# A change to a kernel

A Trainium2 kernel in raw Bass. Each change is traced through the code before it is run; then its result is given, and at the end why.

## The inputs

From the reference program:

~~~python
kernel_name = 'mk_adj_preln_d2_adj_r2_13f6dd'
~~~

The reference program's inputs, by name, type and shape:

~~~text
x: float32 [2048, 512]
adj: float32 [2048, 2048]
L0_gnn_adj_scaling_factor: float32 []
L0_gnn_weight: float32 [512, 512]
L0_gnn_wgt_alpha: float32 []
L0_gnn_act_alpha: float32 []
L0_gnn_act_alpha2: float32 []
~~~

## The kernel

This version passes the check below.

~~~python
import numpy as np
import concourse.bass as bass
from concourse import mybir
from contextlib import ExitStack
P = 128
N = 2048
D = 512
T = N // P
KD = D // P
W = N // 2
B = W // P
UNITS = 2 * T
PAIR = 2 * N
RING = 4
AHEAD = 12
ACT_LEVELS = 2 ** 4 - 1
WGT_LEVELS = 2 ** 3 - 1
SA = 256.0
SG = 256.0
SZ = 32.0
GROUPS = (0, 2, 4, 6, 10, 12, T)
LATE_GROUPS = (0, 13, T)
LATE_SUMS = (0, 1, 2, 3)
EPS = 1e-5
def gnn_kernel(nc, x, adj, adj_scale, weight, wgt_alpha, act_alpha, act_alpha2, out):
    f32, f16, i16 = mybir.dt.float32, mybir.dt.float16, mybir.dt.int16
    ALU, ACT, AXIS = mybir.AluOpType, mybir.ActivationFunctionType, mybir.AxisListType
    ds = bass.ds
    ctx = ExitStack()
    with ctx:
        def sb(name, cols, dt=f32):
            return ctx.enter_context(nc.sbuf_tensor(name, [P, cols], dt))
        def pb(name, cols, dt=f32):
            return ctx.enter_context(nc.psum_tensor(name, [P, cols], dt))
        def sem(name):
            return ctx.enter_context(nc.semaphore(name))
        at = sb("at", T * PAIR, f16)
        feat = sb("feat", T * D)
        featp = feat[:, :].bitcast(f16)
        small = sb("small", T * D, f16)
        a_in = sb("a_in", 4 * W)
        zp = a_in[:, :].bitcast(f16)
        split = sb("split", 2 * 2 * W, f16)
        splitf = split[:, :].bitcast(f32)
        tmp = sb("tmp", 2 * D)
        ident = sb("ident", P, f16)
        ident32 = sb("ident32", P)
        mean_of = sb("mean_of", P)
        scal = sb("scal", 4)
        rec = sb("rec", 4)
        cst = sb("cst", 8)
        c_act, c_sup, c_out, c_wgt = cst[:, 0:1], cst[:, 1:2], cst[:, 2:3], cst[:, 3:4]
        b_wgt = cst[:, 4:5]
        st = sb("st", 8 * 6)
        mv = sb("mv", T * 2)
        mv3 = mv[:, :].rearrange("p (t two) -> p t two", two=2)
        pause = sb("pause", 1)
        var = sb("var", 2 * T)
        inv = sb("inv", 2 * T)
        nt1 = sb("nt1", 2 * T)
        nt2 = sb("nt2", 2 * T)
        rowsum = sb("rowsum", UNITS)
        mask = sb("mask", T)
        rd = sb("rd", T)
        shift = sb("shift", T)
        cz = sb("cz", T)
        wstat = sb("wstat", 4)
        colp = sb("colp", UNITS * B)
        late_shift = sb("late_shift", T)
        cols = sb("cols", T)
        def late(tile, off, cols, dt):
            v = at[:, tile * PAIR + off:tile * PAIR + off + cols * (2 if dt == f32 else 1)]
            return v.bitcast(f32) if dt == f32 else v
        w_raw = late(14, 0, KD * D, f32)
        w_num = late(13, 0, KD * D, f16)
        w_int = late(13, 2048, KD * D, f16)
        xq = [late(12, 1024 * k, 2 * D, f16) for k in range(2)]
        sq = [late(11, 1024 * k, 2 * D, f16) for k in range(2)]
        hT = [late(10, 1024 * k, 2 * D, f16) for k in range(2)]
        ps_a = pb("ps_a", 2 * D)
        ps_b = pb("ps_b", 2 * D)
        ps_p = pb("ps_p", 2 * D)
        ps_h = pb("ps_h", D)
        ps_m = pb("ps_m", D)
        BANK = [ps_a[:, 0:D], ps_a[:, D:2 * D], ps_b[:, 0:D], ps_b[:, D:2 * D], ps_h[:, :], ps_m[:, :],
                ps_p[:, 0:D], ps_p[:, D:2 * D]]
        def turn_bank(u):
            return ps_p if u < 2 else ps_b if u % 2 == 0 else ps_a
        def turn_before(u):
            return 0 if u in (0, 2) else u - 1 if u > 3 else 1 if u == 1 else 0
        hT_ps_bank = [ps_h[:, :].bitcast(f16), ps_m[:, :].bitcast(f16)]
        def sup_banks(m):
            return ps_b if m % 2 == 0 else ps_a
        def l0_bank(r):
            if r >= 14:
                return (ps_h, ps_m)[r - 14][:, :]
            return ps_p[:, (r % 2) * D:(r % 2 + 1) * D]
        scal_in = sem("scal_in")
        w_in = [sem("w_in0"), sem("w_in1")]
        x_in = [sem(f"x_in{n}") for n in range(T // 2)]
        a_arr = [sem(f"a_arr{k}") for k in range(AHEAD)]
        s_pre = [sem(f"s_pre{k}") for k in range(2)]
        s_arr = [sem(f"s_arr{k}") for k in range(4)]
        x1_stored = [sem(f"x1_stored{t}") for t in range(T)]
        x1_back = [sem(f"x1_back{k}") for k in range(4)]
        out_stored = sem("out_stored")
        consts = sem("consts")
        chain = sem("chain")
        var_ready = sem("var_ready")
        sd_ready = sem("sd_ready")
        wst_ready = sem("wst_ready")
        wst_ps = sem("wst_ps")
        w_scaled = sem("w_scaled")
        w_ready = sem("w_ready")
        c_wgt_ready = sem("c_wgt_ready")
        shift_ready = sem("shift_ready")
        xn_ready = sem("xn_ready")
        hT_ps = sem("hT_ps")
        hT_ready = sem("hT_ready")
        sup_ps = sem("sup_ps")
        sup_out = sem("sup_out")
        sq_ready = sem("sq_ready")
        turned = sem("turned")
        rs_done = sem("rs_done")
        athi = sem("athi")
        atlo = sem("atlo")
        prod_done = sem("prod_done")
        x1_ready = sem("x1_ready")
        gt_ready = sem("gt_ready")
        ghi = sem("ghi")
        late_ready = sem("late_ready")
        g_ready = sem("g_ready")
        sum_ready = sem("sum_ready")
        shi = sem("shi")
        slo = sem("slo")
        half_used = sem("half_used")
        z_ps = sem("z_ps")
        zhi = sem("zhi")
        z_ready = sem("z_ready")
        y_done = sem("y_done")
        y_out = sem("y_out")
        block = ctx.enter_context(nc.Block())
        x_tiles = x.rearrange("(t p) d -> p t d", p=P)
        out_tiles = out.rearrange("(t p) d -> p t d", p=P)
        feat3 = feat[:, :].rearrange("p (t d) -> p t d", d=D)
        at4 = at[:, :].rearrange("p (r two i) -> p r two i", two=2, i=N)
        def unit_in(u):
            if RING <= u < AHEAD:
                return late((9, 8, 7, 15)[(u - RING) // 2], u % 2 * 2 * W, W, f32)
            return a_in[:, (u % RING) * W:(u % RING + 1) * W]
        def before(u):
            return u - AHEAD if u < AHEAD + RING else u - RING
        def sum_in(v):
            if v == 0:
                return splitf[:, W:2 * W]
            if v == 1:
                return tmp[:, :]
            k = (v - 2) % 4
            return a_in[:, k * W:(k + 1) * W]
        def sum_arrival(v):
            return s_pre[v] if v < 2 else s_arr[(v - 2) % 4]
        def sum_arrivals(v):
            return 16 if v < 2 else 16 * ((v - 2) // 4 + 1)
        def used(v):
            return v - v // T + 1
        def part(k, lo):
            return split[:, (2 * k + lo) * W:(2 * k + lo + 1) * W]
        def at_half(r, lo, h):
            return at[:, r * PAIR + lo * N + h * W:r * PAIR + lo * N + (h + 1) * W]
        def at_block(r, lo, j):
            return at[:, ds(r * PAIR + lo * N + j * P, P)]
        def at_across(h, lo, j):
            return at4[:, B * h:B * (h + 1), lo, j * P:(j + 1) * P]
        def g_part(t, lo):
            return featp[:, ds(t * 2 * D + lo * D, D)]
        def z_part(j, lo):
            if j < B:
                return small[:, (2 * j + lo) * D:(2 * j + lo + 1) * D]
            return zp[:, (2 * (j - B) + lo) * D:(2 * (j - B) + lo + 1) * D]
        def arr_sem(u):
            return a_arr[u] if u < AHEAD else a_arr[u % RING]
        TURNS = {r: [2 * r + 4, 2 * r + 5] for r in range(4, T - 2)}
        TURNS.update({1: [4, 5, 6], 2: [7, 8], 3: [9, 10, 11]})
        def arrivals(u):
            return 16 if u < AHEAD else 16 * ((u - AHEAD) // RING + 2)
        @block.sync
        def _(sp):
            def load_x(n):
                sp.dma_start(feat3[:, 2 * n:2 * n + 2, :], x_tiles[:, 2 * n:2 * n + 2, :]).then_inc(x_in[n], 16)
            def rows(u):
                sp.dma_start(unit_in(u), adj[(u // 2) * P:(u // 2 + 1) * P, (u % 2) * W:(u % 2 + 1) * W])\
                  .then_inc(arr_sem(u), 16)
            def rows_again(u):
                sp.wait_ge(turned, before(u) + 1)
                sp.wait_ge(rs_done, before(u) + 1)
                rows(u)
            def store_x1(t):
                sp.wait_ge(x1_ready, t + 1)
                sp.dma_start(out_tiles[:, t:t + 1, :], feat3[:, t:t + 1, :]).then_inc(x1_stored[t], 16)
            def sums(v):
                h, j = v // T, v % T
                sp.dma_start(sum_in(v), adj[j * P:(j + 1) * P, h * W:(h + 1) * W]).then_inc(sum_arrival(v), 16)
            for h in range(2):
                sp.dma_start(w_raw[:, 2 * h * D:2 * (h + 1) * D].rearrange("p (k d) -> p k d", d=D),
                             weight.rearrange("(k p) d -> p k d", p=P)[:, 2 * h:2 * h + 2, :]).then_inc(w_in[h], 16)
            for n in range(4):
                load_x(n)
            rows(0)
            rows(1)
            for n in range(4, T // 2):
                load_x(n)
            for u in range(2, AHEAD):
                rows(u)
            sums(0)
            sums(1)
            for u in range(AHEAD, UNITS):
                rows_again(u)
                if u % 2 and u >= 13:
                    store_x1((u - 13) // 2)
            store_x1(10)
            for v in range(2, 6):
                sp.wait_ge(turned, UNITS - 6 + v + 1)
                sp.wait_ge(rs_done, UNITS - 6 + v + 1)
                sums(v)
            store_x1(11)
            store_x1(12)
            for v in range(6, UNITS):
                if v in (6, 7, 8):
                    store_x1(v + 7)
                sp.wait_ge(slo, v - 3)
                sums(v)
            sp.wait_ge(z_ps, 2 * B)
            for k in range(4):
                for t in range(4 * k, 4 * k + 4):
                    sp.wait_ge(x1_stored[t], 16)
                sp.dma_start(feat3[:, 4 * k:4 * k + 4, :], out_tiles[:, 4 * k:4 * k + 4, :]).then_inc(x1_back[k], 16)
            for t in range(T):
                sp.wait_ge(y_out, t + 1)
                sp.dma_start(out_tiles[:, t:t + 1, :], feat3[:, t:t + 1, :]).then_inc(out_stored, 16)
            sp.wait_ge(out_stored, 16 * T)
        @block.gpsimd
        def _(pool):
            nc.gpsimd.memset(mean_of[:, :], 1.0 / P).then_inc(consts, 1)
            nc.gpsimd.memset(ident32[:, :], 0.0).then_inc(consts, 1)
            pool.wait_ge(consts, 2)
            nc.gpsimd.affine_select(out=ident32[:, :], in_=ident32[:, :], compare_op=ALU.not_equal, fill=1.0,
                                    base=0, pattern=[[-1, P]], channel_multiplier=1).then_inc(consts, 1)
            pool.wait_ge(consts, 3)
            nc.gpsimd.tensor_copy(ident[:, :], ident32[:, :]).then_inc(consts, 1)
            def scale_weights(h):
                pool.wait_ge(c_wgt_ready, 1)
                nc.gpsimd.tensor_scalar(w_num[:, 2 * h * D:2 * (h + 1) * D].bitcast(i16),
                                        w_raw[:, 2 * h * D:2 * (h + 1) * D], c_wgt, b_wgt, ALU.mult, ALU.add)\
                  .then_inc(w_scaled, 1)
            scale_weights(0)
            scale_weights(1)
        @block.scalar
        def _(act):
            for n, v in ((2, act_alpha), (1, wgt_alpha), (3, act_alpha2), (0, adj_scale)):
                act.dma_start(scal[:, n:n + 1], v.partition_broadcast(P)).then_inc(scal_in, 16)
            def root(n, a, b):
                act.wait_ge(var_ready, n)
                nc.scalar.activation(nt1[:, a:b], var[:, a:b], ACT.Sqrt).then_inc(sd_ready, 1)
            def group_root(g):
                root(g + 1, GROUPS[g] + (g > 0), GROUPS[g + 1] + 1)
            def late_sqrt(g):
                root(len(GROUPS) + g, 0 if g == 0 else T + LATE_GROUPS[g], T + LATE_GROUPS[g + 1])
            def row_sum(u):
                act.wait_ge(arr_sem(u), arrivals(u))
                act.wait_ge(turned, u + 1)
                nc.scalar.activation(unit_in(u), unit_in(u), ACT.Copy, accum_out=rowsum[:, u:u + 1]).then_inc(rs_done, 1)
            def hi_turned(u):
                act.wait_ge(turned, u + 1)
                nc.scalar.activation(at_half(u // 2, 0, u % 2), turn_bank(u)[:, :], ACT.Copy, scale=SA)\
                  .then_inc(athi, 1)
            def normalise(n):
                if 2 * n in GROUPS:
                    act.wait_ge(shift_ready, GROUPS.index(2 * n) + 1)
                if n >= 2:
                    act.wait_ge(hT_ps, n - 1)
                for t in (2 * n, 2 * n + 1):
                    last = nc.scalar.activation(xq[n % 2][:, (t % 2) * D:(t % 2 + 1) * D].bitcast(i16),
                                                feat[:, t * D:(t + 1) * D],
                                                ACT.Relu, bias=shift[:, t:t + 1], scale=rd[:, t:t + 1])
                last.then_inc(xn_ready, 1)
            def scale_support(m):
                act.wait_ge(sup_ps, m + 1)
                if m >= 2:
                    act.wait_ge(sq_ready, m - 1)
                nc.scalar.activation(sq[m % 2].bitcast(i16), sup_banks(m)[:, :], ACT.Relu, scale=c_sup)\
                  .then_inc(sup_out, 1)
            def g_tile(t):
                act.wait_ge(late_ready, 1 + (t >= LATE_GROUPS[1]))
                if t >= 2:
                    act.wait_ge(g_ready, t - 1)
                else:
                    act.wait_ge(slo, 2)
                nc.scalar.activation(tmp[:, (t % 2) * D:(t % 2 + 1) * D], feat[:, t * D:(t + 1) * D], ACT.Relu,
                                     bias=late_shift[:, t:t + 1], scale=rd[:, t:t + 1]).then_inc(gt_ready, 1)
            def g_hi(t):
                act.wait_ge(x1_stored[t], 16)
                act.wait_ge(gt_ready, t + 1)
                nc.scalar.activation(g_part(t, 0), tmp[:, (t % 2) * D:(t % 2 + 1) * D], ACT.Copy).then_inc(ghi, 1)
            def sum_hi(v):
                act.wait_ge(sum_ready, v + 1)
                if v >= 2 and (v - 2) % T == T - 1:
                    act.wait_ge(z_ps, B * ((v - 2) // T + 1))
                elif v >= 2:
                    act.wait_ge(half_used, used(v - 2))
                nc.scalar.activation(part(v % 2, 0), sum_in(v), ACT.Copy).then_inc(shi, 1)
            def z_hi(t):
                act.wait_ge(z_ps, t + 1)
                nc.scalar.activation(z_part(t, 0), BANK[t % B], ACT.Copy, scale=cz[:, t:t + 1]).then_inc(zhi, 1)
            group_root(0)
            normalise(0)
            group_root(1)
            normalise(1)
            scale_support(0)
            group_root(2)
            hi_turned(0)
            normalise(2)
            scale_support(1)
            hi_turned(1)
            group_root(3)
            normalise(3)
            scale_support(2)
            normalise(4)
            group_root(4)
            scale_support(3)
            normalise(5)
            scale_support(4)
            group_root(5)
            normalise(6)
            scale_support(5)
            normalise(7)
            scale_support(6)
            scale_support(7)
            hi_turned(2)
            hi_turned(3)
            for u in range(4, UNITS):
                hi_turned(u)
                if u < 8:
                    row_sum(2 * u - 8)
                    row_sum(2 * u - 7)
                else:
                    row_sum(u)
                if u == 22:
                    sum_hi(0)
                if u == 26:
                    sum_hi(1)
            late_sqrt(0)
            g_tile(0)
            g_hi(0)
            g_tile(1)
            g_hi(1)
            late_sqrt(1)
            for v in range(2, T):
                g_tile(v)
                sum_hi(v)
                g_hi(v)
            sum_hi(T)
            for t in range(B - 1):
                z_hi(t)
            sum_hi(T + 1)
            z_hi(B - 1)
            for v in range(T + 2, UNITS):
                sum_hi(v)
            for t in range(B, T):
                z_hi(t)
        @block.vector
        def _(dve):
            count = [0]
            def link(ins, fill=None):
                ins.then_inc(chain, 1)
                count[0] += 1
                if fill:
                    fill()
                dve.wait_ge(chain, count[0])
            def rsqrt(n, s, fill=()):
                fill = list(fill) + [None] * (4 - len(fill))
                dve.wait_ge(sd_ready, n)
                link(nc.vector.reciprocal(s(inv), s(nt1)), fill[0])
                link(nc.vector.tensor_tensor(s(nt2), s(inv), s(inv), ALU.mult), fill[1])
                link(nc.vector.tensor_tensor(s(nt2), s(nt2), s(var), ALU.mult), fill[2])
                link(nc.vector.tensor_scalar(s(nt2), s(nt2), -0.5, 1.5, ALU.mult, ALU.add), fill[3])
            def stats(t):
                return st[:, 24 + 6 * (t % 4):30 + 6 * (t % 4)]
            def bn(t):
                if t % 2 == 0:
                    dve.wait_ge(x_in[t // 2], 16)
                return nc.vector.bn_stats(stats(t), feat[:, t * D:(t + 1) * D])
            def aggr(n, fill=None):
                for t in (2 * n, 2 * n + 1):
                    last = nc.vector.bn_aggr(mv[:, 2 * t:2 * t + 2], stats(t))
                link(last, fill)
            def group_var(a, b):
                nc.vector.tensor_scalar(var[:, a + 1:b + 1], mv3[:, a:b, 1], EPS, None, ALU.add).then_inc(var_ready, 1)
            def group_scale(n, fill=()):
                a, b = GROUPS[n], GROUPS[n + 1]
                skip = 1 if a else 0
                fill = list(fill) + [None] * (5 - len(fill))
                rsqrt(n + 1, lambda t: t[:, a + skip:b + 1], fill[:4])
                link(nc.vector.scalar_tensor_tensor(rd[:, a:b], inv[:, a + 1:b + 1], c_act, nt2[:, a + 1:b + 1],
                                                    ALU.mult, ALU.mult), fill[4])
                nc.vector.scalar_tensor_tensor(shift[:, a:b], mv3[:, a:b, 0], -1.0, rd[:, a:b],
                                               ALU.mult, ALU.mult).then_inc(shift_ready, 1)
            def clamp_rows(m):
                dve.wait_ge(hT_ps, m + 1)
                if m >= 2:
                    dve.wait_ge(sup_ps, m - 1)
                nc.vector.tensor_scalar(hT[m % 2], hT_ps_bank[m % 2].bitcast(i16), float(ACT_LEVELS), None, ALU.min)\
                  .then_inc(hT_ready, 1)
            def clamp_support(m):
                dve.wait_ge(sup_out, m + 1)
                nc.vector.tensor_scalar(small[:, 2 * m * D:2 * (m + 1) * D], sq[m % 2].bitcast(i16), float(ACT_LEVELS),
                                        None, ALU.min).then_inc(sq_ready, 1)
            def clamp_weights(h):
                dve.wait_ge(w_scaled, h + 1)
                nc.vector.tensor_scalar(w_int[:, 2 * h * D:2 * (h + 1) * D],
                                        w_num[:, 2 * h * D:2 * (h + 1) * D].bitcast(i16),
                                        float(WGT_LEVELS), float(-WGT_LEVELS), ALU.min, ALU.max).then_inc(w_ready, 1)
            def column_sum(u):
                dve.wait_ge(athi, u + 1)
                nc.vector.tensor_reduce(colp[:, u * B:(u + 1) * B],
                                        turn_bank(u)[:, :].rearrange("p (b i) -> p b i", i=P), AXIS.X, ALU.add)
            def column_sum_late(u):
                both = at4[:, u // 2, :, (u % 2) * W:(u % 2 + 1) * W].rearrange("p two (b i) -> p b two i", i=P)
                return nc.vector.tensor_reduce(colp[:, u * B:(u + 1) * B], both, AXIS.XY, ALU.add)
            def lo_turned(u):
                dve.wait_ge(athi, u + 1)
                nc.vector.scalar_tensor_tensor(at_half(u // 2, 1, u % 2), turn_bank(u)[:, :], SA,
                                               at_half(u // 2, 0, u % 2), ALU.mult, ALU.subtract).then_inc(atlo, 1)
            for k in range(KD):
                if k % 2 == 0:
                    dve.wait_ge(w_in[k // 2], 16)
                last = nc.vector.bn_stats(st[:, 6 * k:6 * k + 6], w_raw[:, k * D:(k + 1) * D])
            link(last)
            nc.vector.bn_aggr(wstat[:, 0:2], st[:, 0:6 * KD]).then_inc(wst_ready, 1)
            bn(0)
            dve.wait_ge(wst_ready, 1)
            dve.wait_ge(wst_ps, 1)
            link(nc.vector.tensor_tensor(wstat[:, 2:3], wstat[:, 0:1], ps_m[:, 0:1], ALU.subtract))
            nc.vector.scalar_tensor_tensor(wstat[:, 3:4], wstat[:, 2:3], wstat[:, 2:3], wstat[:, 1:2],
                                           ALU.mult, ALU.add).then_inc(wst_ready, 1)
            link(bn(1))
            aggr(0)
            dve.wait_ge(scal_in, 64)
            nc.vector.reciprocal(rec[:, :], scal[:, :])
            dve.wait_ge(wst_ps, 2)
            nc.vector.tensor_scalar(var[:, 0:1], ps_m[:, 1:2], float(D * D) / float(D * D - 1), None, ALU.mult)
            group_var(GROUPS[0], GROUPS[1])
            def scales():
                nc.vector.tensor_scalar(c_act, rec[:, 2:3], float(ACT_LEVELS), None, ALU.mult)
                nc.vector.tensor_scalar(c_sup, scal[:, 2:3], scal[:, 1:2], 1.0 / WGT_LEVELS, ALU.mult, ALU.mult)
            def more_scales():
                nc.vector.tensor_scalar(c_out, rec[:, 0:1], scal[:, 0:1], scal[:, 3:4], ALU.mult, ALU.mult)
            def weights_scale():
                link(nc.vector.tensor_tensor(inv[:, 0:1], inv[:, 0:1], nt2[:, 0:1], ALU.mult))
                link(nc.vector.tensor_scalar(c_wgt, inv[:, 0:1], rec[:, 1:2], float(WGT_LEVELS), ALU.mult, ALU.mult))
                nc.vector.tensor_scalar(b_wgt, ps_m[:, 0:1], c_wgt, -1.0, ALU.mult, ALU.mult).then_inc(c_wgt_ready, 1)
            def last_scales():
                nc.vector.tensor_scalar(c_sup, c_sup, rec[:, 3:4], None, ALU.mult)
                nc.vector.tensor_scalar(c_out, c_out, 1.0 / (ACT_LEVELS * SA), None, ALU.mult)
            group_scale(0, [scales, more_scales])
            weights_scale()
            last_scales()
            bn(2)
            link(bn(3))
            aggr(1)
            group_var(GROUPS[1], GROUPS[2])
            bn(4)
            clamp_rows(0)
            group_scale(1)
            clamp_weights(0)
            clamp_weights(1)
            link(bn(5))
            aggr(2)
            group_var(GROUPS[2], GROUPS[3])
            clamp_rows(1)
            bn(6)
            group_scale(2)
            link(bn(7), lambda: clamp_support(0))
            aggr(3, lambda: bn(8))
            lo_turned(0)
            link(bn(9))
            aggr(4)
            group_var(GROUPS[3], GROUPS[4])
            clamp_rows(2)
            clamp_support(1)
            bn(10)
            group_scale(3)
            lo_turned(1)
            link(bn(11))
            aggr(5)
            group_var(GROUPS[4], GROUPS[5])
            clamp_rows(3)
            clamp_support(2)
            bn(12)
            group_scale(4)
            bn(13)
            link(bn(14), lambda: clamp_rows(4))
            aggr(6, lambda: clamp_support(3))
            link(bn(15))
            aggr(7)
            group_var(GROUPS[5], GROUPS[6])
            clamp_rows(5)
            group_scale(5)
            clamp_support(4)
            clamp_rows(6)
            clamp_support(5)
            clamp_rows(7)
            clamp_support(6)
            clamp_support(7)
            lo_turned(2)
            lo_turned(3)
            def x1_tile(r):
                dve.wait_ge(prod_done, r + 1)
                xr = feat[:, r * D:(r + 1) * D]
                nc.vector.scalar_tensor_tensor(xr, l0_bank(r), c_out, xr, ALU.mult, ALU.add).then_inc(x1_ready, 1)
                dve.wait_ge(x1_ready, r + 1)
                link(nc.vector.bn_stats(stats(r), xr))
                nc.vector.bn_aggr(mv[:, 2 * r:2 * r + 2], stats(r))
            def turned_out(u):
                column_sum(u)
                lo_turned(u)
            def late_var(g):
                a, b = LATE_GROUPS[g], LATE_GROUPS[g + 1]
                link(nc.vector.memset(pause[:, :], 0.0))
                nc.vector.tensor_scalar(var[:, T + a:T + b], mv3[:, a:b, 1], EPS, None, ALU.add).then_inc(var_ready, 1)
            def late_scale(g):
                a, b = LATE_GROUPS[g], LATE_GROUPS[g + 1]
                first = 0 if g == 0 else T + a
                rsqrt(len(GROUPS) + g, lambda t: t[:, first:T + b])
                link(nc.vector.tensor_tensor(inv[:, first:T + b], inv[:, first:T + b], nt2[:, first:T + b], ALU.mult))
                if g == 0:
                    link(nc.vector.tensor_tensor(inv[:, 0:T], inv[:, 0:T], mask[:, :], ALU.mult))
                    nc.vector.tensor_scalar(cz[:, :], inv[:, 0:T], 0.5 * SZ / (SA * SG), None, ALU.mult)
                link(nc.vector.scalar_tensor_tensor(rd[:, a:b], inv[:, T + a:T + b], SG, inv[:, a:b],
                                                    ALU.mult, ALU.mult))
                nc.vector.scalar_tensor_tensor(late_shift[:, a:b], mv3[:, a:b, 0], -1.0, rd[:, a:b],
                                               ALU.mult, ALU.mult).then_inc(late_ready, 1)
            def g_low(t):
                dve.wait_ge(ghi, t + 1)
                nc.vector.tensor_tensor(g_part(t, 1), tmp[:, (t % 2) * D:(t % 2 + 1) * D], g_part(t, 0),
                                        ALU.subtract).then_inc(g_ready, 1)
            def sum_unit(v):
                h, j = v // T, v % T
                u = sum_in(v)
                u3 = u.rearrange("p (t i) -> p t i", i=P)
                dve.wait_ge(sum_arrival(v), sum_arrivals(v))
                link(nc.vector.scalar_tensor_tensor(u3, u3, SA, at_across(h, 0, j), ALU.mult, ALU.add))
                last = nc.vector.tensor_tensor(u3, u3, at_across(h, 1, j), ALU.add)
                if j // B == h:
                    link(last)
                    diag = u[:, (j % B) * P:(j % B + 1) * P]
                    last = nc.vector.scalar_tensor_tensor(diag, ident[:, :], 2 * SA, diag, ALU.mult, ALU.add)
                last.then_inc(sum_ready, 1)
            def sum_lo(v):
                dve.wait_ge(shi, v + 1)
                nc.vector.tensor_tensor(part(v % 2, 1), sum_in(v), part(v % 2, 0), ALU.subtract).then_inc(slo, 1)
            def z_lo(t):
                dve.wait_ge(zhi, t + 1)
                nc.vector.scalar_tensor_tensor(z_part(t, 1), BANK[t % B], cz[:, t:t + 1], z_part(t, 0),
                                               ALU.mult, ALU.subtract).then_inc(z_ready, 1)
            for r in range(1, 14):
                now = TURNS[r]
                turned_out(now[0])
                x1_tile(r - 1)
                for u in now[1:]:
                    turned_out(u)
                if r - 4 in LATE_SUMS:
                    column_sum_late(r - 4)
                if r == 8:
                    sum_unit(0)
                if r == 9:
                    sum_lo(0)
                if r == 10:
                    sum_unit(1)
                if r == 11:
                    sum_lo(1)
            a, b = LATE_SUMS[0] * B, (LATE_SUMS[-1] + 1) * B
            link(nc.vector.memset(pause[:, :], 0.0))
            link(nc.vector.tensor_scalar(colp[:, a:b], colp[:, a:b], 1.0 / SA, None, ALU.mult))
            nc.vector.tensor_reduce(cols[:, :], colp[:, :].rearrange("p (r t) -> p t r", t=T), AXIS.X, ALU.add)
            rs3 = rowsum[:, :].rearrange("p (t two) -> p t two", two=2)
            dve.wait_ge(rs_done, UNITS)
            link(nc.vector.tensor_tensor(nt2[:, 0:T], rs3[:, :, 0], rs3[:, :, 1], ALU.add))
            link(nc.vector.tensor_tensor(nt2[:, 0:T], nt2[:, 0:T], cols[:, :], ALU.add))
            link(nc.vector.tensor_scalar(nt2[:, 0:T], nt2[:, 0:T], 0.5, 1.0, ALU.mult, ALU.add))
            link(nc.vector.tensor_scalar(mask[:, :], nt2[:, 0:T], 0.0, None, ALU.is_gt))
            nc.vector.tensor_scalar(var[:, 0:T], nt2[:, 0:T], 1e-30, None, ALU.max)
            late_var(0)
            late_scale(0)
            x1_tile(13)
            g_low(0)
            sum_unit(2)
            g_low(1)
            x1_tile(14)
            sum_unit(3)
            x1_tile(15)
            late_var(1)
            late_scale(1)
            sum_lo(2)
            g_low(2)
            for v in range(3, T):
                if v + 1 < T:
                    sum_unit(v + 1)
                sum_lo(v)
                g_low(v)
            sum_unit(T)
            sum_unit(T + 1)
            sum_lo(T)
            for t in range(B - 1):
                z_lo(t)
            sum_lo(T + 1)
            z_lo(B - 1)
            sum_unit(T + 2)
            for v in range(T + 2, UNITS):
                if v + 1 < UNITS:
                    sum_unit(v + 1)
                sum_lo(v)
            for t in range(B, T):
                z_lo(t)
            for t in range(T):
                dve.wait_ge(y_done, t + 1)
                dve.wait_ge(x1_back[t // 4], 16)
                xr = feat[:, t * D:(t + 1) * D]
                nc.vector.scalar_tensor_tensor(xr, BANK[t % 2], 1.0 / (SA * SZ), xr, ALU.mult, ALU.add)\
                  .then_inc(y_out, 1)
        @block.tensor
        def _(pe):
            pe.wait_ge(consts, 4)
            for n, col in enumerate((0, 3)):
                pe.wait_ge(wst_ready, n + 1)
                nc.tensor.matmul(ps_m[:, n:n + 1], mean_of[:, :], wstat[:, col:col + 1], start=True, stop=True)\
                  .then_inc(wst_ps, 1)
            def keep_warm(products):
                for _ in range(products):
                    nc.tensor.matmul(ps_a[:, D:D + P], mean_of[:, :], mean_of[:, :], start=True, stop=True)
            def support(m):
                pe.wait_ge(hT_ready, m + 1)
                if m >= 2:
                    pe.wait_ge(sup_out, m - 1)
                for t in range(2):
                    for k in range(KD):
                        last = nc.tensor.matmul(sup_banks(m)[:, t * D:(t + 1) * D],
                                                hT[m % 2][:, (t * KD + k) * P:(t * KD + k + 1) * P],
                                                w_int[:, k * D:(k + 1) * D], start=(k == 0), stop=(k == KD - 1))
                last.then_inc(sup_ps, 1)
            def transpose_rows(n):
                pe.wait_ge(xn_ready, n + 1)
                if n == 1:
                    pe.wait_ge(c_wgt_ready, 1)
                if n >= 2:
                    pe.wait_ge(hT_ready, n - 1)
                for k in range(2 * KD):
                    last = nc.tensor.transpose(hT_ps_bank[n % 2][:, k * P:(k + 1) * P], xq[n % 2][:, k * P:(k + 1) * P],
                                               ident[:, :])
                last.then_inc(hT_ps, 1)
            def turn(u):
                pe.wait_ge(arr_sem(u), arrivals(u))
                if turn_before(u):
                    pe.wait_ge(atlo, turn_before(u))
                if u in (2, 3):
                    pe.wait_ge(sup_out, T // 2 - 3 + u)
                for k in range(B):
                    last = nc.tensor.transpose(turn_bank(u)[:, k * P:(k + 1) * P], unit_in(u)[:, k * P:(k + 1) * P],
                                               ident32[:, :])
                last.then_inc(turned, 1)
            def layer0(r, js):
                if js[0] == 0:
                    if 2 <= r < 14:
                        pe.wait_ge(x1_ready, r - 1)
                    pe.wait_ge(atlo, 2 * r + 2)
                for j in js:
                    if r == 0 and j % 2 == 0:
                        pe.wait_ge(sq_ready, j // 2 + 1)
                    for lo in range(2):
                        last = nc.tensor.matmul(l0_bank(r), at_block(r, lo, j), small[:, j * D:(j + 1) * D],
                                                start=(j == 0 and lo == 0), stop=(j == T - 1 and lo == 1))
                if js[-1] == T - 1:
                    last.then_inc(prod_done, 1)
            keep_warm(12)
            transpose_rows(0)
            keep_warm(4)
            pe.wait_ge(w_ready, 2)
            support(0)
            keep_warm(2)
            transpose_rows(1)
            turn(0)
            support(1)
            turn(1)
            transpose_rows(2)
            support(2)
            transpose_rows(3)
            layer0(0, [0, 1])
            support(3)
            transpose_rows(4)
            layer0(0, [2, 3])
            support(4)
            transpose_rows(5)
            layer0(0, [4, 5])
            support(5)
            transpose_rows(6)
            layer0(0, [6, 7])
            support(6)
            transpose_rows(7)
            support(7)
            layer0(0, [8, 9])
            turn(2)
            layer0(0, [10, 11])
            turn(3)
            layer0(0, [12, 13, 14, 15])
            for r in range(1, 14):
                now = TURNS[r]
                turn(now[0])
                layer0(r, list(range(0, 4)))
                turn(now[1])
                layer0(r, list(range(4, 10)))
                if len(now) > 2:
                    turn(now[2])
                layer0(r, list(range(10, T)))
            layer0(14, list(range(T)))
            layer0(15, list(range(T)))
            def second(h, first, k, j, v):
                pe.wait_ge(slo, v + 1)
                if h == 0:
                    pe.wait_ge(g_ready, j + 1)
                for t in (0, 1, 2, 3, 6, 7, 4, 5) if first and h == 0 else range(B):
                    if first:
                        if h == 0:
                            if t == 0:
                                pe.wait_ge(atlo, UNITS)
                            if t >= 4:
                                pe.wait_ge(x1_ready, (15, 16, 13, 14)[t - 4])
                        else:
                            pe.wait_ge(z_ready, t + 1)
                    for lo, g_lo in ((0, 0), (0, 1), (1, 0)):
                        last = nc.tensor.matmul(BANK[t], part(k, lo)[:, t * P:(t + 1) * P], g_part(j, g_lo),
                                                start=(first and lo + g_lo == 0), stop=False)
                last.then_inc(half_used, 1)
            def second_last(h, k, j, v):
                pe.wait_ge(slo, v + 1)
                if h == 0:
                    pe.wait_ge(g_ready, j + 1)
                for t in range(B):
                    for lo, g_lo in ((0, 0), (0, 1), (1, 0)):
                        last = nc.tensor.matmul(BANK[t], part(k, lo)[:, t * P:(t + 1) * P], g_part(j, g_lo),
                                                start=False, stop=(lo == 1))
                    last.then_inc(z_ps, 1)
            def sweep(h):
                v = T * h
                second(h, True, 0, 0, v)
                second(h, False, 1, 1, v + 1)
                with pe.Fori(1, T // 2 - 1) as c:
                    for k in range(2):
                        second(h, False, k, 2 * c + k, v + 2 * c + k)
                second(h, False, 0, T - 2, v + T - 2)
                second_last(h, 1, T - 1, v + T - 1)
            sweep(0)
            sweep(1)
            def third(c, n, first):
                t = 2 * c + n
                if first:
                    pe.wait_ge(z_ready, B + n + 1)
                else:
                    pe.wait_ge(y_out, t - 1)
                for j in range(T):
                    if first and j >= B:
                        pe.wait_ge(z_ready, j + 1)
                    for lo, z_lo in ((0, 0), (0, 1), (1, 0)):
                        last = nc.tensor.matmul(BANK[n], at_block(t, lo, j), z_part(j, z_lo),
                                                start=(j == 0 and lo + z_lo == 0), stop=(j == T - 1 and lo == 1))
                last.then_inc(y_done, 1)
            third(0, 0, True)
            third(0, 1, True)
            with pe.Fori(1, T // 2) as c:
                for n in range(2):
                    third(c, n, False)
_INS = ["x", "adj", "L0_gnn_adj_scaling_factor", "L0_gnn_weight", "L0_gnn_wgt_alpha", "L0_gnn_act_alpha",
        "L0_gnn_act_alpha2"]
def kernel(**inputs):
    import concourse.bacc as bacc
    from concourse.bass_utils import run_bass_kernel_spmd
    nc = bacc.Bacc("TRN2", target_bir_lowering=False, num_devices=1)
    arrays, args = {}, []
    for name in _INS:
        a = np.ascontiguousarray(inputs[name])
        if a.ndim == 0:
            a = a.reshape(1)
        arrays[f"in_{name}"] = a
        args.append(nc.dram_tensor(f"in_{name}", a.shape, mybir.dt.from_np(a.dtype), kind="ExternalInput").ap())
    args.append(nc.dram_tensor("out_0", (N, D), mybir.dt.float32, kind="ExternalOutput").ap())
    gnn_kernel(nc, *args)
    r = run_bass_kernel_spmd(nc, [arrays], core_ids=[0])
    return r.results[0]["out_0"]
~~~

## The check

Each version is built for the chip and then run in the instruction-level simulator with its race detector on. The run must end, and the outputs must be finite and agree with the reference within bounds. A version can fail by a data race, a semaphore race, a deadlock, NaN or inf, wrong values, a read of memory that it has not written, or a refusal by the build. The simulator fills memory that was never written with NaN and refuses most reads of bytes that still belong to an earlier tile.

## Change 1, to the kernel above

~~~diff
--- before.py
+++ after.py
@@ -18,7 +18,7 @@
 SA = 256.0
 SG = 256.0
 SZ = 32.0
-GROUPS = (0, 2, 4, 6, 10, 12, T)
+GROUPS = (0, 2, 4, 8, 12, T)
 LATE_GROUPS = (0, 13, T)
 LATE_SUMS = (0, 1, 2, 3)
 EPS = 1e-5
@@ -46,10 +46,11 @@
         ident = sb("ident", P, f16)
         ident32 = sb("ident32", P)
         mean_of = sb("mean_of", P)
+        scal_row = sb("scal_row", 4)
         scal = sb("scal", 4)
         rec = sb("rec", 4)
         cst = sb("cst", 8)
-        c_act, c_sup, c_out, c_wgt = cst[:, 0:1], cst[:, 1:2], cst[:, 2:3], cst[:, 3:4]
+        k_act, c_sup, c_out, k_wgt = cst[:, 0:1], cst[:, 1:2], cst[:, 2:3], cst[:, 3:4]
         b_wgt = cst[:, 4:5]
         st = sb("st", 8 * 6)
         mv = sb("mv", T * 2)
@@ -57,6 +58,7 @@
         pause = sb("pause", 1)
         var = sb("var", 2 * T)
         inv = sb("inv", 2 * T)
+        c_wgt = inv[:, 0:1]
         nt1 = sb("nt1", 2 * T)
         nt2 = sb("nt2", 2 * T)
         rowsum = sb("rowsum", UNITS)
@@ -96,6 +98,7 @@
                 return (ps_h, ps_m)[r - 14][:, :]
             return ps_p[:, (r % 2) * D:(r % 2 + 1) * D]
         scal_in = sem("scal_in")
+        scal_ps = sem("scal_ps")
         w_in = [sem("w_in0"), sem("w_in1")]
         x_in = [sem(f"x_in{n}") for n in range(T // 2)]
         a_arr = [sem(f"a_arr{k}") for k in range(AHEAD)]
@@ -203,11 +206,11 @@
             for h in range(2):
                 sp.dma_start(w_raw[:, 2 * h * D:2 * (h + 1) * D].rearrange("p (k d) -> p k d", d=D),
                              weight.rearrange("(k p) d -> p k d", p=P)[:, 2 * h:2 * h + 2, :]).then_inc(w_in[h], 16)
-            for n in range(4):
+            for n in range(2):
                 load_x(n)
             rows(0)
             rows(1)
-            for n in range(4, T // 2):
+            for n in range(2, T // 2):
                 load_x(n)
             for u in range(2, AHEAD):
                 rows(u)
@@ -240,24 +243,22 @@
             sp.wait_ge(out_stored, 16 * T)
         @block.gpsimd
         def _(pool):
+            nc.gpsimd.memset(scal_row[:, :], 0.0).then_inc(consts, 1)
             nc.gpsimd.memset(mean_of[:, :], 1.0 / P).then_inc(consts, 1)
             nc.gpsimd.memset(ident32[:, :], 0.0).then_inc(consts, 1)
-            pool.wait_ge(consts, 2)
+            pool.wait_ge(consts, 3)
             nc.gpsimd.affine_select(out=ident32[:, :], in_=ident32[:, :], compare_op=ALU.not_equal, fill=1.0,
                                     base=0, pattern=[[-1, P]], channel_multiplier=1).then_inc(consts, 1)
-            pool.wait_ge(consts, 3)
+            pool.wait_ge(consts, 4)
             nc.gpsimd.tensor_copy(ident[:, :], ident32[:, :]).then_inc(consts, 1)
-            def scale_weights(h):
-                pool.wait_ge(c_wgt_ready, 1)
-                nc.gpsimd.tensor_scalar(w_num[:, 2 * h * D:2 * (h + 1) * D].bitcast(i16),
-                                        w_raw[:, 2 * h * D:2 * (h + 1) * D], c_wgt, b_wgt, ALU.mult, ALU.add)\
-                  .then_inc(w_scaled, 1)
-            scale_weights(0)
-            scale_weights(1)
+            pool.wait_ge(c_wgt_ready, 1)
+            nc.gpsimd.tensor_scalar(w_num[:, 0:2 * D].bitcast(i16), w_raw[:, 0:2 * D], c_wgt, b_wgt, ALU.mult, ALU.add)\
+              .then_inc(w_scaled, 1)
         @block.scalar
         def _(act):
+            act.wait_ge(consts, 1)
             for n, v in ((2, act_alpha), (1, wgt_alpha), (3, act_alpha2), (0, adj_scale)):
-                act.dma_start(scal[:, n:n + 1], v.partition_broadcast(P)).then_inc(scal_in, 16)
+                act.dma_start(scal_row[0:1, n:n + 1], v.partition_broadcast(1)).then_inc(scal_in, 16)
             def root(n, a, b):
                 act.wait_ge(var_ready, n)
                 nc.scalar.activation(nt1[:, a:b], var[:, a:b], ACT.Sqrt).then_inc(sd_ready, 1)
@@ -281,7 +282,7 @@
                 for t in (2 * n, 2 * n + 1):
                     last = nc.scalar.activation(xq[n % 2][:, (t % 2) * D:(t % 2 + 1) * D].bitcast(i16),
                                                 feat[:, t * D:(t + 1) * D],
-                                                ACT.Relu, bias=shift[:, t:t + 1], scale=rd[:, t:t + 1])
+                                                ACT.Relu, bias=shift[:, t:t + 1], scale=inv[:, t + 1:t + 2])
                 last.then_inc(xn_ready, 1)
             def scale_support(m):
                 act.wait_ge(sup_ps, m + 1)
@@ -314,27 +315,25 @@
             group_root(0)
             normalise(0)
             group_root(1)
+            scale_support(0)
             normalise(1)
-            scale_support(0)
+            hi_turned(0)
             group_root(2)
-            hi_turned(0)
+            hi_turned(1)
             normalise(2)
+            normalise(3)
             scale_support(1)
-            hi_turned(1)
+            scale_support(2)
             group_root(3)
-            normalise(3)
-            scale_support(2)
+            scale_support(3)
             normalise(4)
+            normalise(5)
             group_root(4)
-            scale_support(3)
-            normalise(5)
+            normalise(6)
             scale_support(4)
-            group_root(5)
-            normalise(6)
-            scale_support(5)
             normalise(7)
-            scale_support(6)
-            scale_support(7)
+            for m in range(5, T // 2):
+                scale_support(m)
             hi_turned(2)
             hi_turned(3)
             for u in range(4, UNITS):
@@ -394,15 +393,16 @@
                     last = nc.vector.bn_aggr(mv[:, 2 * t:2 * t + 2], stats(t))
                 link(last, fill)
             def group_var(a, b):
-                nc.vector.tensor_scalar(var[:, a + 1:b + 1], mv3[:, a:b, 1], EPS, None, ALU.add).then_inc(var_ready, 1)
-            def group_scale(n, fill=()):
+                nc.vector.tensor_scalar(var[:, a + 1:b + 1], mv3[:, a:b, 1], EPS, k_act, ALU.add, ALU.mult).then_inc(var_ready, 1)
+            def group_scale(n):
                 a, b = GROUPS[n], GROUPS[n + 1]
-                skip = 1 if a else 0
-                fill = list(fill) + [None] * (5 - len(fill))
-                rsqrt(n + 1, lambda t: t[:, a + skip:b + 1], fill[:4])
-                link(nc.vector.scalar_tensor_tensor(rd[:, a:b], inv[:, a + 1:b + 1], c_act, nt2[:, a + 1:b + 1],
-                                                    ALU.mult, ALU.mult), fill[4])
-                nc.vector.scalar_tensor_tensor(shift[:, a:b], mv3[:, a:b, 0], -1.0, rd[:, a:b],
+                c = slice(a + (1 if a else 0), b + 1)
+                dve.wait_ge(sd_ready, n + 1)
+                link(nc.vector.reciprocal(inv[:, c], nt1[:, c]))
+                link(nc.vector.tensor_tensor(nt2[:, c], inv[:, c], var[:, c], ALU.mult))
+                link(nc.vector.tensor_tensor(nt2[:, c], nt2[:, c], nt1[:, c], ALU.add))
+                link(nc.vector.reciprocal(inv[:, c], nt2[:, c]))
+                nc.vector.scalar_tensor_tensor(shift[:, a:b], mv3[:, a:b, 0], -1.0, inv[:, a + 1:b + 1],
                                                ALU.mult, ALU.mult).then_inc(shift_ready, 1)
             def clamp_rows(m):
                 dve.wait_ge(hT_ps, m + 1)
@@ -414,8 +414,12 @@
                 dve.wait_ge(sup_out, m + 1)
                 nc.vector.tensor_scalar(small[:, 2 * m * D:2 * (m + 1) * D], sq[m % 2].bitcast(i16), float(ACT_LEVELS),
                                         None, ALU.min).then_inc(sq_ready, 1)
+            def scale_weights(h):
+                link(nc.vector.tensor_scalar(w_num[:, 2 * h * D:2 * (h + 1) * D].bitcast(i16),
+                                             w_raw[:, 2 * h * D:2 * (h + 1) * D], c_wgt, b_wgt, ALU.mult, ALU.add))
             def clamp_weights(h):
-                dve.wait_ge(w_scaled, h + 1)
+                if h == 0:
+                    dve.wait_ge(w_scaled, 1)
                 nc.vector.tensor_scalar(w_int[:, 2 * h * D:2 * (h + 1) * D],
                                         w_num[:, 2 * h * D:2 * (h + 1) * D].bitcast(i16),
                                         float(WGT_LEVELS), float(-WGT_LEVELS), ALU.min, ALU.max).then_inc(w_ready, 1)
@@ -430,6 +434,15 @@
                 dve.wait_ge(athi, u + 1)
                 nc.vector.scalar_tensor_tensor(at_half(u // 2, 1, u % 2), turn_bank(u)[:, :], SA,
                                                at_half(u // 2, 0, u % 2), ALU.mult, ALU.subtract).then_inc(atlo, 1)
+            dve.wait_ge(scal_ps, 1)
+            link(nc.vector.tensor_scalar(scal[:, :], ps_m[:, 2:6], float(P), None, ALU.mult))
+            nc.vector.reciprocal(rec[:, :], scal[:, :])
+            nc.vector.tensor_scalar(k_act, scal[:, 2:3], scal[:, 2:3], 0.25 / ACT_LEVELS ** 2, ALU.mult, ALU.mult)
+            link(nc.vector.tensor_scalar(k_wgt, scal[:, 1:2], scal[:, 1:2], 0.25 / WGT_LEVELS ** 2, ALU.mult, ALU.mult))
+            nc.vector.tensor_scalar(c_sup, scal[:, 2:3], scal[:, 1:2], 1.0 / WGT_LEVELS, ALU.mult, ALU.mult)
+            link(nc.vector.tensor_scalar(c_out, rec[:, 0:1], scal[:, 0:1], scal[:, 3:4], ALU.mult, ALU.mult))
+            nc.vector.tensor_scalar(c_sup, c_sup, rec[:, 3:4], None, ALU.mult)
+            nc.vector.tensor_scalar(c_out, c_out, 1.0 / (ACT_LEVELS * SA), None, ALU.mult)
             for k in range(KD):
                 if k % 2 == 0:
                     dve.wait_ge(w_in[k // 2], 16)
@@ -444,67 +457,55 @@
                                            ALU.mult, ALU.add).then_inc(wst_ready, 1)
             link(bn(1))
             aggr(0)
-            dve.wait_ge(scal_in, 64)
-            nc.vector.reciprocal(rec[:, :], scal[:, :])
             dve.wait_ge(wst_ps, 2)
-            nc.vector.tensor_scalar(var[:, 0:1], ps_m[:, 1:2], float(D * D) / float(D * D - 1), None, ALU.mult)
-            group_var(GROUPS[0], GROUPS[1])
-            def scales():
-                nc.vector.tensor_scalar(c_act, rec[:, 2:3], float(ACT_LEVELS), None, ALU.mult)
-                nc.vector.tensor_scalar(c_sup, scal[:, 2:3], scal[:, 1:2], 1.0 / WGT_LEVELS, ALU.mult, ALU.mult)
-            def more_scales():
-                nc.vector.tensor_scalar(c_out, rec[:, 0:1], scal[:, 0:1], scal[:, 3:4], ALU.mult, ALU.mult)
-            def weights_scale():
-                link(nc.vector.tensor_tensor(inv[:, 0:1], inv[:, 0:1], nt2[:, 0:1], ALU.mult))
-                link(nc.vector.tensor_scalar(c_wgt, inv[:, 0:1], rec[:, 1:2], float(WGT_LEVELS), ALU.mult, ALU.mult))
-                nc.vector.tensor_scalar(b_wgt, ps_m[:, 0:1], c_wgt, -1.0, ALU.mult, ALU.mult).then_inc(c_wgt_ready, 1)
-            def last_scales():
-                nc.vector.tensor_scalar(c_sup, c_sup, rec[:, 3:4], None, ALU.mult)
-                nc.vector.tensor_scalar(c_out, c_out, 1.0 / (ACT_LEVELS * SA), None, ALU.mult)
-            group_scale(0, [scales, more_scales])
-            weights_scale()
-            last_scales()
+            nc.vector.tensor_scalar(var[:, 0:1], ps_m[:, 1:2], float(D * D) / float(D * D - 1), k_wgt, ALU.mult, ALU.mult)
+            group_var(0, GROUPS[1])
+            group_scale(0)
+            link(nc.vector.tensor_scalar(b_wgt, ps_m[:, 0:1], c_wgt, -1.0, ALU.mult, ALU.mult))
+            nc.vector.memset(pause[:, :], 0.0).then_inc(c_wgt_ready, 1)
+            scale_weights(1)
             bn(2)
+            clamp_weights(1)
+            clamp_weights(0)
+            clamp_rows(0)
             link(bn(3))
             aggr(1)
             group_var(GROUPS[1], GROUPS[2])
             bn(4)
-            clamp_rows(0)
             group_scale(1)
-            clamp_weights(0)
-            clamp_weights(1)
-            link(bn(5))
+            bn(5)
+            bn(6)
+            link(bn(7))
             aggr(2)
+            aggr(3)
             group_var(GROUPS[2], GROUPS[3])
             clamp_rows(1)
-            bn(6)
             group_scale(2)
-            link(bn(7), lambda: clamp_support(0))
-            aggr(3, lambda: bn(8))
+            clamp_support(0)
+            bn(8)
+            bn(9)
+            clamp_rows(2)
             lo_turned(0)
-            link(bn(9))
+            clamp_rows(3)
+            bn(10)
+            link(bn(11))
             aggr(4)
+            aggr(5)
             group_var(GROUPS[3], GROUPS[4])
-            clamp_rows(2)
             clamp_support(1)
-            bn(10)
             group_scale(3)
+            clamp_support(2)
+            for t in range(12, 15):
+                bn(t)
+            link(bn(15))
+            aggr(6)
+            aggr(7)
+            group_var(GROUPS[4], GROUPS[5])
+            clamp_rows(4)
+            group_scale(4)
+            clamp_rows(5)
+            clamp_support(3)
             lo_turned(1)
-            link(bn(11))
-            aggr(5)
-            group_var(GROUPS[4], GROUPS[5])
-            clamp_rows(3)
-            clamp_support(2)
-            bn(12)
-            group_scale(4)
-            bn(13)
-            link(bn(14), lambda: clamp_rows(4))
-            aggr(6, lambda: clamp_support(3))
-            link(bn(15))
-            aggr(7)
-            group_var(GROUPS[5], GROUPS[6])
-            clamp_rows(5)
-            group_scale(5)
             clamp_support(4)
             clamp_rows(6)
             clamp_support(5)
@@ -629,7 +630,9 @@
                   .then_inc(y_out, 1)
         @block.tensor
         def _(pe):
-            pe.wait_ge(consts, 4)
+            pe.wait_ge(consts, 5)
+            pe.wait_ge(scal_in, 64)
+            nc.tensor.matmul(ps_m[:, 2:6], mean_of[:, :], scal_row[:, :], start=True, stop=True).then_inc(scal_ps, 1)
             for n, col in enumerate((0, 3)):
                 pe.wait_ge(wst_ready, n + 1)
                 nc.tensor.matmul(ps_m[:, n:n + 1], mean_of[:, :], wstat[:, col:col + 1], start=True, stop=True)\
@@ -671,6 +674,8 @@
                 if js[0] == 0:
                     if 2 <= r < 14:
                         pe.wait_ge(x1_ready, r - 1)
+                    pe.wait_ge(atlo, 2 * r + 1)
+                if js[0] <= B <= js[-1]:
                     pe.wait_ge(atlo, 2 * r + 2)
                 for j in js:
                     if r == 0 and j % 2 == 0:
@@ -680,31 +685,30 @@
                                                 start=(j == 0 and lo == 0), stop=(j == T - 1 and lo == 1))
                 if js[-1] == T - 1:
                     last.then_inc(prod_done, 1)
-            keep_warm(12)
+            keep_warm(16)
             transpose_rows(0)
-            keep_warm(4)
+            keep_warm(5)
             pe.wait_ge(w_ready, 2)
             support(0)
-            keep_warm(2)
+            turn(0)
+            turn(1)
             transpose_rows(1)
-            turn(0)
             support(1)
-            turn(1)
             transpose_rows(2)
+            transpose_rows(3)
             support(2)
-            transpose_rows(3)
+            support(3)
             layer0(0, [0, 1])
-            support(3)
+            layer0(0, [2, 3])
             transpose_rows(4)
-            layer0(0, [2, 3])
+            transpose_rows(5)
             support(4)
-            transpose_rows(5)
             layer0(0, [4, 5])
             support(5)
+            layer0(0, [6, 7])
             transpose_rows(6)
-            layer0(0, [6, 7])
+            transpose_rows(7)
             support(6)
-            transpose_rows(7)
             support(7)
             layer0(0, [8, 9])
             turn(2)
~~~

### Trace

1. The diff, hunk by hunk.
- `GROUPS` becomes `(0, 2, 4, 8, 12, T)`, so there are five groups and `len(GROUPS)` is 6.
- New `scal_row` [P, 4]; `c_act` and `c_wgt` in `cst` become `k_act` and `k_wgt`; `c_wgt` is now `inv[:, 0:1]`.
- New semaphore `scal_ps`.
- SP loads two `x` pairs before `rows(0)` instead of four.
- Pool adds a memset of `scal_row`, shifts its `consts` waits by one, and scales only weight half 0.
- ACT waits `consts` 1 and loads the four scalars into row 0 of `scal_row`.
- `normalise` takes its scale from `inv[:, t + 1:t + 2]`; the ACT order changes.
- `group_var` and `group_scale` use a new Newton form. DVE scales weight half 1. The scalar set-up moves to the front and reads `ps_m[:, 2:6]`. The DVE order changes, `lo_turned(0)` and `lo_turned(1)` included.
- PE waits `consts` 5 and `scal_in` 64, then multiplies into `ps_m[:, 2:6]`.
- `layer0` waits `atlo` 2r+1 first, and 2r+2 only for the list holding j = 8.
- The PE order changes: `turn(0)` and `turn(1)` now stand before `transpose_rows(1)`.

2. Pool increments `consts` five times: three memsets, `affine_select`, `tensor_copy`. ACT's wait for 1 is met by the `scal_row` memset, which is first in the Pool queue. Each Q7 core finishes its share of one instruction before starting the next, so the first completion is that memset's. The DMAs then write only partition 0. PE waits for all 64 of `scal_in`, so no partial count can let it through.

3. Is the broadcast by matmul right? `mean_of` is 1/128 and only row 0 of `scal_row` is non-zero. Every partition of `ps_m[:, 2:6]` gets value/128, and DVE multiplies by `float(P)`. The next write into that bank waits on `wst_ready` 1, which DVE raises after the linked read of `ps_m[:, 2:6]`. The bank is not shared in time.

4. Arithmetic of the new roots. With v = (var+EPS)·(alpha/2L)², `nt1` = s is about sqrt(v). `inv*var + nt1` is v/s + s, twice the refined root, that is alpha·sigma/L. Its reciprocal is L/(alpha·sigma), the value wanted in `inv[:, t+1]`. Column 0 is the same with `k_wgt`. `k_act` and `k_wgt` are written before a linked instruction, and their readers come later. `rd` is written again by `late_scale` before `g_tile` reads it.

5. Counts for the groups. `normalise(n)` waits at 2n = 0, 4, 8, 12 (and at 2n = 2 for n = 1): `GROUPS` holds 0, 2, 4, 8, 12, so n = 0, 1, 2, 4, 6 wait for 1 to 5. `normalise(3)` has t = 6, 7, which the group 4..8 covers. The late roots use 6 and 7, matching five group increments plus the late ones. Nothing is off here.

6. Weights. Pool writes half 0 of `w_num` and raises `w_scaled`. DVE writes half 1 and links it before `clamp_weights(1)`. `clamp_weights(0)` waits `w_scaled` 1, and PE waits `w_ready` 2. Since b_wgt is linked before the `pause` memset raises `c_wgt_ready`, Pool reads finished scalars.

7. Now the new PE order against the new DVE order. PE, after the warm-up products: `transpose_rows(0)`, `keep_warm(5)`, wait `w_ready` 2, `support(0)`, `turn(0)`, `turn(1)`, `transpose_rows(1)`. DVE reaches `clamp_weights(1)`, `clamp_weights(0)`, `clamp_rows(0)` with `hT_ps` = 1, so `hT_ready` = 1 and `support(0)` runs. `turn(0)` needs only `arr_sem(0)` at 16 because `turn_before(0)` is 0. It runs and `turned` = 1.

8. What does `turn(1)` wait for? `turn_before(1)` evaluates `0 if u in (0, 2) else u - 1 if u > 3 else 1 if u == 1 else 0`, which is 1. So PE stands at `pe.wait_ge(atlo, 1)`. The only increment of `atlo` is in `lo_turned`, and the first is `lo_turned(0)` on DVE.

9. Can DVE reach `lo_turned(0)`? After `clamp_rows(0)` the list is `bn(3)`, `aggr(1)`, `group_var`, `bn(4)`, `group_scale(1)`, `bn(5)` to `bn(7)`, `aggr(2)`, `aggr(3)`, `group_var(GROUPS[2], GROUPS[3])`, `clamp_rows(1)`, `group_scale(2)`, `clamp_support(0)`, `bn(8)`, `bn(9)`, `clamp_rows(2)`, `lo_turned(0)`. `clamp_rows(1)` begins with `dve.wait_ge(hT_ps, 2)`. `hT_ps` is raised only by `transpose_rows`. Its second increment is from `transpose_rows(1)`, which stands behind `turn(1)` on PE.

10. Does another engine break the loop? ACT goes on: `group_root(1)`, `scale_support(0)`, `normalise(1)`, `hi_turned(0)`, `group_root(2)`, then `hi_turned(1)` waits `turned` 2 and stops too. ACT raises neither `atlo` nor `hT_ps`. In the version before, `transpose_rows(1)` preceded both turns, so `clamp_rows(1)` could pass and `lo_turned(0)` followed. Here PE waits `atlo` 1 while DVE waits `hT_ps` 2: a closed cycle. Even `clamp_rows(2)`, also before `lo_turned(0)`, needs `transpose_rows(2)`, still further behind `turn(1)`.

11. The remaining place: `layer0`. `turn(1)` fills all of `ps_p` (eight blocks of 128 columns), and `l0_bank(0)` is `ps_p[:, 0:D]`. `layer0(0, [0, 1])` now waits only `atlo` 1, while `lo_turned(1)`, the last reader of that bank, comes after `clamp_support(3)` on DVE. The old wait for 2r+2 = 2 protected the bank; the new one does not. That would be a PSUM overwrite and race. It sits behind `turn(1)` on PE and so is never reached. For r from 1 to 13, `js` lists 0..3, 4..9 and 10..15 place the 2r+2 wait before block 8, as the reads need.

12. Weighing. Two faults stand. The cycle of steps 8 to 10 depends on no timing: each queue holds its order and each semaphore has one source. It is met before the `ps_p` overwrite of step 11, whose instruction never issues. The scalar broadcast, roots and weight split hold up. The forecast is that the run stops with PE in `turn(1)`, DVE in `clamp_rows(1)` and ACT in `hi_turned(1)`.

Verdict before the run: it deadlocks (chance of passing: 2 in 100).

### Result

The version deadlocked.

~~~text
DeadlockException: Deadlock detected!
simulate(): machine quiescent with 31 timeline(s) still parked — deadlock:
  core 0 I-1602: parked on SemWait { wait: SyncWait { sync_type: semaphore, id: 170, ant_name: Some("atlo"), wait_mode: sem_ge_imm, wait_value: Some(1), wait_reg: None }, receive_overhead_ns: 29 }
  core 0 I-323: parked on SemWait { wait: SyncWait { sync_type: semaphore, id: 167, ant_name: Some("turned"), wait_mode: sem_ge_imm, wait_value: Some(2), wait_reg: None }, receive_overhead_ns: 8 }
  core 0 I-3639: parked on SemWait { wait: SyncWait { sync_type: semaphore, id: 96, ant_name: Some("barrier_Pool_Activation_PE_DVE_SP_gather"), wait_mode: sem_ge_imm, wait_value: Some(4), wait_reg: None }, receive_overhead_ns: 8 }
[cut]
~~~

## Trying a fix

Steps 8 to 10 found this cycle: I-1602 waiting for `atlo` 1 is PE in `turn(1)`, I-323 waiting for `turned` 2 is ACT in `hi_turned(1)`; the list is cut. Repair needs earlier low halves, and step 11's bank guard for `layer0(0)`.

~~~diff
--- before.py
+++ after.py
@@ -480,4 +480,5 @@
             aggr(3)
             group_var(GROUPS[2], GROUPS[3])
+            lo_turned(0)
             clamp_rows(1)
             group_scale(2)
@@ -486,5 +487,5 @@
             bn(9)
             clamp_rows(2)
-            lo_turned(0)
+            lo_turned(1)
             clamp_rows(3)
             bn(10)
@@ -506,5 +507,4 @@
             clamp_rows(5)
             clamp_support(3)
-            lo_turned(1)
             clamp_support(4)
             clamp_rows(6)
@@ -675,5 +675,5 @@
                     if 2 <= r < 14:
                         pe.wait_ge(x1_ready, r - 1)
-                    pe.wait_ge(atlo, 2 * r + 1)
+                    pe.wait_ge(atlo, 2 * r + 1 + (r == 0))
                 if js[0] <= B <= js[-1]:
                     pe.wait_ge(atlo, 2 * r + 2)
~~~

`lo_turned(0)` now needs only `hi_turned(0)`, so `turn(1)` and then `transpose_rows(1)` can issue before `clamp_rows(1)` waits. `lo_turned(1)` comes before `clamp_rows(3)`, so the restored wait for `atlo` 2 ahead of `layer0(0, [0, 1])` closes no cycle through `transpose_rows(4)` and protects `ps_p`. Later rows keep the split wait. The remaining counts trace through; the main risk is a fault in the new scalar or root code that the deadlock hid. Chance of passing: 84 in 100.

The patched version passed the check.

The run confirms that the deadlock is gone and the race detector is quiet (the patched version was not run on a chip). The patch cures both faults; no run tested a hunk alone. Row 0 gives up starting before `lo_turned(1)`; later rows keep the split wait. Moving `turn(1)` just behind `transpose_rows(1)` on PE, with nothing else changed, would not end the deadlock. `clamp_rows(2)` also stands before `lo_turned(0)` in the failing version, and it waits for `transpose_rows(2)`, which would still be behind `turn(1)`.

## Why change 1 failed

The rule comes from the code: two in-order queues deadlock when each waits for an increment queued behind the other's wait. Before the change, `transpose_rows(1)` stood ahead of both turns, `lo_turned(0)` stood ahead of `clamp_rows(2)`, and row 0 waited for `atlo` 2 before its first product into `ps_p`. A chip would hang too (not run), since the Trainium skill's page on debugging hangs lists unsatisfiable semaphore waits as a cause of hangs.

The trace in hindsight. The forecast was right. Steps 8 to 10 decided it, and the message shows the PE and ACT waits that they name; the DVE wait is not among the printed lines. Step 4 has a slip that does not touch the verdict: `rd` is not "written again" by `late_scale`, because after the change `group_scale` no longer writes it.

Step 11's overwrite of `ps_p` was never reached, so the failing run does not test it. By the code it is real: `layer0(0, [0, 1])` waited only for `atlo` 1 while `lo_turned(1)` still had to read `ps_p`.

The deadlock does not settle the scalar, root and weight steps; the pass of the patched version, which leaves those lines alone, is consistent with them.

To carry over. When an instruction that waits, such as `turn(1)`, is moved ahead of others on its queue, follow its wait to the releasing instruction and list every earlier wait on that engine; none may need, directly or through another queue, an increment queued behind the moved instruction. When a wait is lowered for operands, check whether the old value also protected the output bank.
